# A change to a kernel

A Trainium2 kernel in raw Bass. Each change is traced through the code before it is run; then its result is given, and at the end why.

## The inputs

The reference program's inputs, by name, type and shape:

~~~text
L0_attn_x: float32 [4, 1024, 256]
L0_attn_Wq: float32 [256, 256]
L0_attn_Wk: float32 [256, 256]
L0_attn_Wv: float32 [256, 256]
L0_attn_Wf1: float32 [256, 32]
L0_attn_Wf2: float32 [32, 256]
L0_attn_Wbeta: float32 [256, 8]
L0_attn_Wog1: float32 [256, 32]
L0_attn_Wog2: float32 [32, 256]
L0_attn_norm_w: float32 [256]
L0_attn_Wo: float32 [256, 256]
L0_ffn_w1: float32 [8, 1024, 256]
L0_ffn_w2: float32 [8, 256, 512]
L0_ffn_router_w: float32 [8, 256]
~~~

## The kernel

This version passes the check below. Parts that the changes do not touch are left out, as marked.

~~~python
import numpy as np
from contextlib import ExitStack
import concourse.bass as bass
from concourse import mybir
F32 = mybir.dt.float32
I32 = mybir.dt.int32
U32 = mybir.dt.uint32
ALU = mybir.AluOpType
ACT = mybir.ActivationFunctionType
AX = mybir.AxisListType
P = 128
BATCH, SEQ, DIM = 4, 1024, 256
TOKENS = BATCH * SEQ
KCH = DIM // P
EXPERTS, INNER, TOPK = 8, 512, 2
# ... lines 16 to 30 left out
HEADS, HD = 8, 32
HQ = P // HD
CHAINS = (HEADS // HQ) * BATCH
RANK = 32
EPS = 1e-6
CT = 16
SUB = 2 * CT
UN = 16
PT = CT * UN
PASSES = SEQ // PT
GS = CT + 1
# ... lines 42 to 49 left out
FG = 2 * RANK + HEADS
def clear(nc, sems):
    nums = sorted(s.num for s in sems)
    starts = [n for i, n in enumerate(nums) if i == 0 or nums[i - 1] != n - 1]
    ends = [n for i, n in enumerate(nums) if i == len(nums) - 1 or nums[i + 1] != n + 1]
# ... lines 55 to 86 left out
    link(dve.scalar_tensor_tensor(out=tmp[:, :], in0=tmp[:, :], scalar=-0.5, in1=var[:, :], op0=ALU.mult, op1=ALU.mult))
    link(dve.scalar_tensor_tensor(out=root[:, :], in0=tmp[:, :], scalar=1.5, in1=root[:, :], op0=ALU.add, op1=ALU.mult))
class Routing:
    def __init__(self, lasting, sb, sem, banks, rw, ident, rows, slot_u):
        self.rw, self.ident = rw, ident
# ... lines 92 to 94 left out
        self.mean, self.var, self.rstd, self.dm = (sb(n, [P, GT]) for n in ("mean", "var", "rstd", "dm"))
        self.prob, self.rank, self.both, self.slot, self.pick = (
            sb(n, [P, GT, EXPERTS]) for n in ("prob", "rank", "both", "slot", "pick"))
# ... lines 98 to 102 left out
        (self.s_stat, self.s_var, self.s_ln, self.s_std, self.s_xn, self.s_tr, self.s_xt, self.s_gate, self.s_sub, self.s_exp,
         self.s_both, self.s_cnt, self.s_rows, self.s_own) = (
            sem("r_" + n) for n in "stat var ln std xn tr xt gate sub exp both cnt rows own".split())
# ... lines 106 to 123 left out
    def link(self, dve, ins):
        self.links += 1
        ins.then_inc(self.s_own, 1)
        dve.wait_ge(self.s_own, self.links)
    def stats_vector(self, dve, x, i):
        dve.bn_stats(self.stats[:, i, :], x[:, i, :]).then_inc(self.s_stat, 1)
    def moments_vector(self, dve, g):
        r = self
        def link(ins):
            r.link(dve, ins)
# ... lines 134 to 140 left out
        dve.scalar_tensor_tensor(out=r.var[:, :], in0=r.dm[:, :], scalar=0.25, in1=r.var[:, :],
                                 op0=ALU.mult, op1=ALU.add).then_inc(r.s_var, 1)
    def norm_vector(self, dve, g, x):
# ... lines 144 to 146 left out
        for i in range(GT):
            dve.tensor_scalar(r.rows[b][:, i, 0:DIM], x[:, i, :], r.mean[:, i:i + 1], r.rstd[:, i:i + 1],
                              ALU.subtract, ALU.mult).then_inc(r.s_xn, 1)
    def logits_vector(self, dve, g):
# ... lines 151 to 154 left out
        dve.tensor_tensor(r.prob[:, :, :], logits, r.tmax[:, :].unsqueeze(2).to_broadcast([P, GT, EXPERTS]), ALU.subtract).then_inc(r.s_sub, 1)
    def choose_vector(self, dve, g, meanwhile=None):
        r, b = self, g % len(self.rows)
        cube3, big = [P, GT, EXPERTS], [P, GT, EXPERTS, EXPERTS]
        def link(ins):
            r.link(dve, ins)
# ... lines 161 to 172 left out
        link(dve.tensor_reduce(r.rank[:, :, :], cube(r.beats), AX.X, ALU.add))
        dve.tensor_scalar(r.both[:, :, :], r.rank[:, :, :], float(TOPK), None, ALU.is_lt).then_inc(r.s_both, 1)
        for c in range(TOPK):
            i = dve.tensor_scalar(r.sel[:, c, :, :], r.rank[:, :, :], float(c), None, ALU.is_equal)
        link(i)
        for c in range(TOPK):
            link(dve.tensor_tensor(r.pick[:, :, :], r.sel[:, c, :, :], r.prob[:, :, :], ALU.mult))
            link(dve.tensor_reduce(r.wtop[:, c, :], r.pick[:, :, :], AX.X, ALU.add))
        link(dve.tensor_scalar(r.wtop[:, :, :], r.wtop[:, :, :], 0.5, None, ALU.mult))
        meta = [r.rows[b][:, :, DIM + i] for i in range(4)]
        dve.tensor_copy(meta[0], r.token)
        dve.tensor_tensor(meta[1], r.wtop[:, 0, :], r.wtop[:, 1, :], ALU.subtract)
        dve.tensor_copy(meta[2], r.wtop[:, 1, :])
        link(dve.tensor_tensor(r.pick[:, :, :], r.sel[:, 0, :, :], r.EXPERT.unsqueeze(1).to_broadcast(cube3), ALU.mult))
        link(dve.tensor_reduce(meta[3], r.pick[:, :, :], AX.X, ALU.add))
        link(dve.tensor_scalar(r.token, r.token, float(SEQ // GROUPS), None, ALU.add))
        if meanwhile is not None:
            meanwhile()
        dve.wait_ge(r.s_cnt, 2 * (g + 1))
        before = r.p_c[0][:, 0:GT * EXPERTS].rearrange("p (i e) -> p i e", e=EXPERTS)
        totals = r.p_c[1][:, 0:GT * EXPERTS].rearrange("p (i e) -> p e i", e=EXPERTS)
        for e in range(EXPERTS):
            i = dve.tensor_tensor_scan(r.upto[:, e, :], r.ones[:, 0:GT], totals[:, e, :], 0.0, ALU.mult, ALU.add)
        link(i)
        link(dve.tensor_tensor(r.slot[:, :, :], r.upto[:, :, :].rearrange("p e i -> p i e"), totals.rearrange("p e i -> p i e"), ALU.subtract))
        link(dve.tensor_tensor(r.slot[:, :, :], r.slot[:, :, :], before, ALU.add))
        link(dve.tensor_tensor(r.slot[:, :, :], r.slot[:, :, :], r.next[:, :].unsqueeze(1).to_broadcast(cube3), ALU.add))
        link(dve.tensor_tensor(r.next[:, :], r.next[:, :], r.upto[:, :, GT - 1], ALU.add))
        for c in range(TOPK):
            link(dve.tensor_tensor(r.pick[:, :, :], r.sel[:, c, :, :], r.slot[:, :, :], ALU.mult))
            link(dve.tensor_reduce(r.slot_f[:, c, :], r.pick[:, :, :], AX.X, ALU.add))
        dve.tensor_copy(r.slot_u[b][:, :, :], r.slot_f[:, :, :]).then_inc(r.s_rows, 1)
    def std_scalar(self, act, g):
        act.wait_ge(self.s_var, g + 1)
# ... lines 207 to 216 stand in the diff
            act.copy(r.xt[n % 2][:, :, :].rearrange("p k t -> p (k t)"), r.p_t[n % 2][:, 0:DIM]).then_inc(r.s_xt, 1)
    def choose_scalar(self, act, g):
# ... lines 219 to 225 stand in the diff
            pe.wait_ge(r.s_xt, n + 1)
            if i == 0 and g > 1:
                pe.wait_ge(r.s_sub, g - 1)
            for k in range(KCH):
                t = pe.matmul(r.p_g[g % 2][:, i * EXPERTS:(i + 1) * EXPERTS], r.xt[n % 2][:, k, :], r.rw[:, k, :], start=(k == 0), stop=(k == KCH - 1))
            t.then_inc(r.s_gate, 1)
        for i in range(GT):
            n = GT * g + i
            pe.wait_ge(r.s_xn, n + 1)
            if n >= 2:
                pe.wait_ge(r.s_xt, n - 1)
            for k in range(KCH):
                t = pe.transpose(r.p_t[n % 2][:, k * P:(k + 1) * P], r.rows[b][:, i, k * P:(k + 1) * P], r.ident[:, :])
# ... lines 239 to 244 stand in the diff
        pe.wait_ge(r.s_both, g + 1)
        if g > 0:
            pe.wait_ge(r.s_rows, g)
        flat = r.both[:, :, :].rearrange("p i e -> p (i e)")
        pe.matmul(r.p_c[0][:, 0:GT * EXPERTS], r.lower[:, :], flat, start=True, stop=True).then_inc(r.s_cnt, 1)
        pe.matmul(r.p_c[1][:, 0:GT * EXPERTS], r.ones[:, :], flat, start=True, stop=True).then_inc(r.s_cnt, 1)
def scatter(pool, rows, slot_u, xs, s_scat):
# ... lines 252 to 254 left out
class Table:
# ... lines 256 to 260 left out
    def empty(self, pool, rows, part):
        pool.memset(rows[:, :], 0.0).then_inc(self.s_zero, 1)
        pool.wait_ge(self.s_zero, 1)
        pool.tensor_scalar(rows[:, DIM:DIM + 1], part, float(TOKENS), None, ALU.add)
        pool.memset(rows[:, XW - 1:XW], -1.0).then_inc(self.s_zero, 1)
    def vector(self, dve, r, tb):
        t = self
        need = tb("need", [P, EXPERTS, TOKENS // P])
        cnt, ntile, tend, room = (tb(n, [P, EXPERTS]) for n in ("cnt", "ntile", "tend", "room"))
        done, tile_f = tb("done", [P, SLOTS, EXPERTS]), tb("tile_f", [P, SLOTS])
        def link(ins):
            r.link(dve, ins)
        dve.tensor_copy(t.tail[:, :], r.next[0:1, :]).then_inc(t.s_tail, 1)
        big = [P, EXPERTS, TOKENS // P]
        link(dve.tensor_tensor(cnt[:, :], r.next[:, :], r.FIRST, ALU.subtract))
        link(dve.tensor_tensor(need[:, :, :], cnt[:, :].unsqueeze(2).to_broadcast(big), r.STEPS.unsqueeze(1).to_broadcast(big), ALU.is_gt))
        link(dve.tensor_reduce(ntile[:, :], need[:, :, :], AX.X, ALU.add))
# ... lines 278 to 297 left out
def ffn_first(nc, tag, x_in, x1, a, xs, pool_sems):
    with ExitStack() as ctx:
# ... lines 300 to 305 left out
        psum = [ctx.enter_context(nc.psum_tensor(f"{tag}_bank{i}", [P, 512], F32)) for i in range(8)]
        ident, rw = sb("ident", [P, P]), sb("rw", [P, KCH, EXPERTS])
        wts = Weights(sb, sem)
        table = Table(sb, sem)
        with ExitStack() as rctx:
            def rb(name, shape, dt=F32):
                return sb(name, shape, dt, rctx)
            s_cst, s_init, s_copy = sem("cst"), sem("init"), sem("copy")
# ... lines 314 to 317 left out
            r = Routing(lasting, rb, sem, psum, rw, ident, [rb(f"rows{i}", [P, GT, XW]) for i in range(GROUPS)],
                        [rb(f"slot_u{i}", [P, TOPK, GT], U32) for i in range(GROUPS)])
            with nc.Block() as block:
                @block.sync
                def _(sp):
                    for g in range(GROUPS):
                        for b in range(BATCH):
                            sp.dma_start(x[g][:, 2 * b:2 * b + 2, :], x_in[b * SEQ + g * PT:b * SEQ + (g + 1) * PT, :].rearrange("(i p) d -> p i d", p=P)).then_inc(s_x[g], 16)
                        if g == 0:
                            sp.dma_start(ident[:, :], a["ident"]).then_inc(s_cst, 16)
                            sp.dma_start(rw[:, :, :], a["rwt"]).then_inc(s_cst, 16)
                            Routing.load(sp, lasting, a, s_cst)
                    for g in range(GROUPS):
                        sp.wait_ge(s_x[g], 16 * BATCH)
# ... lines 332 to 338 left out
                    sp.wait_ge(s_copy, 16 * BATCH * GROUPS)
                @block.vector
                def _(dve):
                    dve.wait_ge(s_cst, 16 * 6)
                    r.link(dve, Routing.start(dve, lasting))
                    for g in range(GROUPS + 1):
                        if g < GROUPS:
                            dve.wait_ge(s_x[g], 16 * BATCH)
# ... lines 347 to 382 left out
        experts(nc, ctx, sb, sem, psum, a, ident, table, wts, READY, xs, x1, pool_sems)
        clear(nc, sems)
def ffn_second(nc, tag, a, table, x2, out, xs, pool_sems):
    with ExitStack() as ctx:
# ... lines 387 to 392 left out
        psum = [ctx.enter_context(nc.psum_tensor(f"{tag}_bank{i}", [P, 512], F32)) for i in range(8)]
        ident, s_copy = sb("ident", [P, P]), sem("copy")
# ... lines 395 to 400 left out
        experts(nc, ctx, sb, sem, psum, a, ident, table, Weights(sb, sem), 0, xs, x2, pool_sems, copy_out)
        clear(nc, sems)
class Weights:
# ... lines 404 to 406 left out
    def load(self, sp, a, which):
        for e in which:
            if e > 0:
                sp.wait_ge(self.s, 32 * e)
            sp.dma_start(self.w1[:, e * 2048:(e + 1) * 2048].rearrange("p (k f) -> p k f", k=KCH), a["w1t"][e]).then_inc(self.s, 16)
# ... lines 412 to 414 left out
def experts(nc, ctx, sb, sem, psum, a, ident, table, wts, loaded, xs, total, pool_sems, finish=None):
# ... lines 416 to 420 left out
    first, weight, place_f = ([sb(f"{n}{i}", [P, 1]) for i in range(2)] for n in ("first", "weight", "place_f"))
    s_out = [pool_sems["out0"], pool_sems["out1"]]
# ... lines 423 to 428 left out
    s_xT, s_xTs, s_first, s_place, s_wt = sem("xT"), sem("xTs"), sem("first"), sem("place"), sem("wt")
    s_g, s_u, s_silu, s_act = sem("g"), sem("u"), sem("silu"), sem("act")
    s_now = [sem("gate_now"), sem("up_now")]
    s_y, s_ys, s_go, s_id = sem("y"), sem("ys"), sem("go"), sem("id")
    def early(m):
        return isinstance(m, int) and m < 2
    def fetch(eng, copy, m, b, half):
# ... lines 436 to 438 left out
        copy(half_now[half][b][:, :, :], src.rearrange("p e k f -> p (e k) f")).then_inc(s_now[half], 1)
    with nc.Block() as block:
        @block.sync
        def _(sp):
# ... lines 443 to 448 left out
            sp.dma_start(ident[:, :], a["ident"]).then_inc(s_id, 16)
# ... lines 450 to 462 left out
            if finish is not None:
                for b in range(2):
                    sp.wait_ge(s_out[b], 16 * (PAIRS + 1 - b))
                finish(sp)
        @block.tensor
        def _(pe):
# ... lines 469 to 475 left out
            def up(m, b, half):
                pe.wait_ge(s_now[half], m + 1)
# ... lines 478 to 487 left out
                t.then_inc(s_g if half == 0 else s_u, 1)
            def down(m, b, e):
# ... lines 490 to 496 left out
                t.then_inc(s_y, 1)
# ... lines 498 to 518 left out
        def _(act):
            def step(m, b, last=False):
# ... lines 521 to 523 left out
                act.copy(rowsT[b][:, :], p_x[b]).then_inc(s_xTs, 1)
                act.wait_ge(s_g, m + 1)
                if not early(m):
                    act.wait_ge(s_y, m - 1)
# ... lines 528 to 538 left out
        def _(dve):
            def meta(m, j, b):
# ... lines 541 to 543 left out
                dve.tensor_tensor(first[b][:, :], rows[b][:, DIM + 3:DIM + 4], table.tab_f[:, bass.ds(m, 1)], ALU.is_equal).then_inc(s_first, 1)
                dve.tensor_copy(place_f[b][:, :], rows[b][:, DIM:DIM + 1]).then_inc(s_place, 1)
                dve.wait_ge(s_first, m + 1)
                dve.scalar_tensor_tensor(out=weight[b][:, :], in0=first[b][:, :], scalar=rows[b][:, DIM + 1:DIM + 2], in1=rows[b][:, DIM + 2:DIM + 3],
                                         op0=ALU.mult, op1=ALU.add).then_inc(s_wt, 1)
            def weigh(m, j, b):
                dve.wait_ge(s_y, m + 1)
                if not early(m):
                    dve.wait_ge(s_out[b], 16 * j)
# ... lines 553 to 578 left out
        def _(pool):
            def step(m, j, b):
                pool.wait_ge(s_ys, m + 1)
                if not (isinstance(m, int) and m == 0):
                    pool.wait_ge(s_out[1 - b], 16 * j if b == 0 else 16 * j + 16)
                pool.sem_inc(s_go, 1)
                pool.indirect_dma_start(total, bass.IndirectOffsetOnAxis(ap=place[b][:, 0:1], axis=0), yout[b][:, :], None,
                                        compute_op=ALU.add).then_inc(s_out[b], 16)
# ... lines 587 to 592 left out
            for b in range(2):
                pool.wait_ge(s_out[b], 16 * (PAIRS + 1 - b))
# ... lines 595 to 608 left out
def attn(nc, x1, x2, xs, w, f_scr, table, pool_sems):
    cst = w
    with ExitStack() as ctx:
# ... lines 612 to 614 left out
        psum = [ctx.enter_context(nc.psum_tensor(f"at_bank{i}", [P, 512], F32)) for i in range(2)]
# ... lines 616 to 618 left out
        wq, wk, wv, wo = (last(n, [P, KCH, DIM]) for n in ("wq", "wk", "wv", "wo"))
        nw, rw = last("nw", [P, KCH]), last("rw", [P, KCH, EXPERTS])
        wcat = last("wcat", [P, KCH, FG])
        wrank = last("wrank", [P, DIM])
        ident, headsum, headcol = last("ident", [P, P]), last("headsum", [P, P]), last("headcol", [P, HD])
        epsk, eps4 = last("epsk", [P, 1]), last("eps4", [P, 1])
        mask = last("mask", [P, UN * GS])
        lasting = Routing.lasting(last, cst)
        k, v, gt = (last(n, [P, CHAINS, PT]) for n in ("k", "v", "gt"))
# ... lines 628 to 630 left out
        lf = ek
        fg = last("fg", [FG, BATCH * PT])
        kept_rows, kept_slots = last("kept_rows", [P, GT, XW]), last("kept_slots", [P, TOPK, GT], U32)
        xT = gt[:, :, :].rearrange("p (k c) t -> p k (c t)", k=KCH)
        S = last("S", [P, CHAINS, HD])
# ... lines 636 to 640 left out
        first_rows = {n: begin.enter_context(nc.sbuf_tensor(f"begin_{n}", [P, BATCH * PT // P, DIM], F32)) for n in ("xa", "ya")}
        first_rows["stats"] = begin.enter_context(nc.sbuf_tensor("begin_stats", [P, BATCH * PT // P, 6], F32))
        with nc.Block() as block:
            @block.sync
            def _(sp):
                for b in range(BATCH):
                    sp.dma_start(first_rows["xa"][:, 2 * b:2 * b + 2, :], token_rows(x1, b * SEQ, PT // P)).then_inc(s_x[b // 2], 16)
                for dst, src in ((wq, "wq"), (wk, "wk"), (wv, "wv"), (wo, "wo"), (wcat, "wcat"), (rw, "rwt")):
                    sp.dma_start(dst[:, :, :], w[src]).then_inc(s_w, 16)
                sp.dma_start(wrank[0:RANK, :], w["wf2"]).then_inc(s_w, 16)
                sp.dma_start(wrank[RANK:2 * RANK, :], w["wog2"]).then_inc(s_w, 16)
                sp.dma_start(wrank[2 * RANK:FG, :], cst["negsel"]).then_inc(s_w, 16)
# ... lines 653 to 658 left out
            def _(dve):
# ... lines 660 to 666 left out
                xa, stats = first_rows["xa"], first_rows["stats"]
                for h in range(2):
                    dve.wait_ge(s_x[h], 16 * BATCH // 2)
                    for i in range(h * BATCH * PT // P // 2, (h + 1) * BATCH * PT // P // 2):
                        dve.bn_stats(stats[:, i, :], xa[:, i, :]).then_inc(s_stat, 1)
# ... lines 672 to 684 left out
        def routing(sb, sem, banks):
            return Routing(lasting, sb, sem, banks, rw, ident, [kept_rows], [kept_slots])
# ... lines 687 to 693 left out
                b["xa"], b["ya"] = (sb(n, [P, BATCH * PT // P, DIM], at=z) for n in ("xa", "ya"))
                b["stats"] = sb("stats", [P, BATCH * PT // P, 6], at=z)
        def one(tag, s, nxt):
            scope, sb, sem, sems = emission(tag)
            with scope:
                b = fetched(sem)
                decays_and_triangles(nc, sb, sem, psum, s, env)
                with ExitStack() as z:
                    rows(sb, z, b, nxt is not None)
# ... lines 703 to 714 left out
QUARTERS = [(g, c) for g in range(2) for c in range(2)]
def both(t, g, c):
    return t[:, g * BATCH + 2 * c:g * BATCH + 2 * c + 2, :].rearrange("p c t -> p (c t)")
def between(nc, sb, sem, psum, prev, nxt, env, z, routing):
    (x2, xs, wq, wk, wo, wcat, wrank, ident, headsum, epsk, eps4, k, q, kb, gt, xT, fg, lf, table, pool_sems) = (
        env[n] for n in ("x2 xs wq wk wo wcat wrank ident headsum epsk eps4 k q kb gt xT fg lf table pool_sems").split())
    o, xr, xa, ya, stats = (z[n] for n in ("o", "xr", "xa", "ya", "stats"))
    ends, begins = prev is not None, nxt is not None
    NT = BATCH * PT // P
    JOBS = [(t, w, g, c) for t, w in ((k, wk), (q, wq)) for g, c in QUARTERS]
    SQUARES = [psum[i] for i in (3, 2, 0, 1)]
    def rows(t, n, b, first=0):
        return t[bass.ds(first + b * SEQ + n * PT, PT), :].rearrange("(i p) d -> p i d", p=P)
    with ExitStack() as scope:
# ... lines 729 to 736 stand in the diff
        s_fg, s_fgc, s_bt, s_beta = sem("fg"), sem("fgc"), sem("bt"), sem("beta")
        s_mm, s_ev, s_lv, s_rv = sem("mm"), sem("ev"), sem("lv"), sem("rv")
        s_y, s_sqy, s_ssy, s_ly, s_ry, s_yn, s_wo, s_out = (sem("y" + n) for n in ("y", "sq", "ss", "l", "r", "n", "wo", "out"))
        s_f, s_a, s_e, s_l, s_lf, s_zero = (sem(n) for n in ("f", "a", "e", "l", "lf", "lz"))
        s_sq, s_ss, s_n1, s_n2, s_kn, s_bb, s_kb = (sem(n) for n in ("sq", "ss", "n1", "n2", "kn", "bb", "kb"))
        r = None
        if ends:
            r = routing(lambda n, sh, dt=F32: sb("r_" + n, sh, dt, at=scope), sem, [psum[0], psum[1]] + [psum[3][:, i * P:(i + 1) * P] for i in range(4)])
            if not begins:
                empty = tb("empty", [P, XW])
        with nc.Block() as block:
            @block.sync
            def _(sp):
                stores = 0
                if ends:
                    for b in range(BATCH):
                        sp.wait_ge(s_out, 2 * b + 2)
                        sp.dma_start(rows(x2, prev, b), xr[:, 2 * b:2 * b + 2, :]).then_inc(s_st, 16)
                        stores += 16
                if not begins:
                    table.tails(sp, empty, xs, s_st)
                    stores += 16 * EXPERTS
                if stores:
                    sp.wait_ge(s_st, stores)
            @block.gpsimd
            def _(pool):
# ... lines 763 to 771 stand in the diff
                        pool.tensor_tensor(sqk[j][:, :], both(k, g, c), both(k, g, c), ALU.mult).then_inc(s_sq, 1)
                if ends:
                    if not begins:
                        table.empty(pool, empty, r.part[:, 0:1])
                        pool.wait_ge(r.s_rows, 1)
                        scatter(pool, r.rows[0], r.slot_u[0], xs, pool_sems["scat"])
                        pool.wait_ge(pool_sems["scat"], (PASSES + 1) * (16 * TOPK * GT))
            @block.tensor
            def _(pe):
                def job(j):
                    t, w, g, c = JOBS[j]
                    if j >= 3:
                        pe.wait_ge(s_ev, j - 2)
                    for kc in range(KCH):
# ... lines 786 to 811 stand in the diff
                        for kc in range(KCH):
# ... lines 813 to 826 stand in the diff
                if ends:
                    r.count_tensor(pe, 0)
                if begins:
                    for j in range(4, 8):
                        job(j)
                    for j in range(4):
                        pe.wait_ge(s_sq, j + 1)
                        pe.wait_ge(s_ev, min(j + 5, 8))
                        if j == 0 and ends:
                            pe.wait_ge(r.s_rows, 1)
                        pe.matmul(SQUARES[j][:, :], headsum[:, :], sqk[j][:, :], start=True, stop=True).then_inc(s_ss, 1)
                    pe.wait_ge(s_beta, 1)
                    for j, (g, c) in enumerate(QUARTERS):
                        pe.wait_ge(s_lf, j + 1)
                        pe.matmul(psum[4 + j][:, :], wrank[2 * RANK:FG, g * P:(g + 1) * P], fg[2 * RANK:FG, c * 512:(c + 1) * 512],
                                  start=True, stop=True).then_inc(s_bb, 1)
            @block.scalar
            def _(act):
                def job(j):
                    t, w, g, c = JOBS[j]
                    act.wait_ge(s_mm, j + 1)
                    act.activation(both(t, g, c), psum[j % 3][:, :], ACT.Silu).then_inc(s_ev, 1)
                def turn(i):
# ... lines 850 to 892 stand in the diff
                    for j in range(4):
                        act.wait_ge(s_e, j + 1)
                        act.activation(lg[j][:, :], lg[j][:, :], ACT.Ln, bias=1.0).then_inc(s_l, 1)
                    act.preload_act_table_set("silu_and_others")
                    for j in range(4):
                        job(j)
                    act.wait_ge(s_fgc, 2)
                    act.activation(fg[2 * RANK:FG, :], fg[2 * RANK:FG, :], ACT.Tanh, scale=0.5).then_inc(s_bt, 1)
# ... lines 901 to 903 left out
                    for first in (0, 2):
                        two = range(first, first + 2)
                        for j in two:
# ... lines 907 to 909 left out
                            act.activation(rn[j % 2][:, :], SQUARES[j][:, :], ACT.Ln, bias=epsk[:, 0:1]).then_inc(s_n1, 1)
                        for j in two:
                            act.wait_ge(s_n1, j + 1)
                            act.activation(rn[j % 2][:, :], rn[j % 2][:, :], ACT.Exp, scale=-0.5).then_inc(s_n2, 1)
            @block.vector
            def _(dve):
                n = [0]
                def link(ins):
# ... lines 918 to 932 stand in the diff
                    dve.tensor_tensor(dm[:, :], dm[:, :], dm[:, :], ALU.mult)
                    dve.tensor_scalar(mean[:, :], mean[:, :], 0.5, None, ALU.mult)
# ... lines 935 to 953 stand in the diff
                            dve.wait_ge(s_wo, i + 1)
                            dve.tensor_tensor(xr[:, i, :], xr[:, i, :], psum[2 + i % 2][:, 0:DIM], ALU.add).then_inc(s_out, 1)
                        if i > 0:
                            dve.wait_ge(s_out, i)
# ... lines 958 to 963 stand in the diff
                    for j in range(4):
                        log_f(j)
                if begins:
                    dve.wait_ge(s_bt, 1)
                    dve.tensor_scalar(fg[2 * RANK:FG, :], fg[2 * RANK:FG, :], 1.0, None, ALU.add).then_inc(s_beta, 1)
                    for j, (g, c) in enumerate(QUARTERS):
                        dve.wait_ge(s_n2, j + 1)
                        dve.tensor_tensor(both(k, g, c), both(k, g, c), rn[j % 2][:, :], ALU.mult).then_inc(s_kn, 1)
                        dve.wait_ge(s_kn, j + 1)
                        dve.wait_ge(s_bb, j + 1)
                        dve.tensor_tensor(both(kb, g, c), both(k, g, c), psum[4 + j][:, :], ALU.mult).then_inc(s_kb, 1)
                if ends and not begins:
                    table.vector(dve, r, tb)
def decays_and_triangles(nc, sb, sem, psum, s, env):
    (k, q, kb, qb, lf, eg, ek, mask, headcol, f_scr) = (
        env[n] for n in "k q kb qb lf eg ek mask headcol f_scr".split())
    HALVES = CHAINS // 2
    with ExitStack() as outer:
# ... lines 982 to 992 left out
        with ExitStack() as scope:
            def tb(name, shape):
                return sb(name, shape, at=scope)
            gs = [tb(f"gs{i}", [P, UN, GS]) for i in range(2)]
# ... lines 997 to 1009 left out
            s_pm, s_gx, s_gs, s_d, s_f = sem("pm"), sem("gx"), sem("gs"), sem("sub"), sem("fd")
# ... lines 1011 to 1032 left out
            with nc.Block() as block:
                @block.vector
                def _(dve):
                    def decay(n):
                        b, c = n % 2, chain(n)
                        if n < 2:
                            dve.tensor_copy(pmask[b], mask[:, 0:HG]).then_inc(s_pm, 1)
                            dve.wait_ge(s_pm, n + 1)
                        else:
                            dve.wait_ge(s_gs, n - 1)
                            dve.wait_ge(s_d, n - 1)
                        for half in range(2):
                            x = slice(half * HG, half * HG + HG)
                            i = dve.tensor_tensor_scan(psum[b][:, x], pmask[b], lf[:, c, x], 0.0, ALU.mult, ALU.add)
                        i.then_inc(s_gx, 1)
                    def differences(n):
# ... lines 1049 to 1055 left out
                        dve.wait_ge(s_f, n + 1)
                        dve.tensor_tensor(ek[:, c, :].rearrange("p (u s) -> p u s", s=GS),
                                          gs[b][:, :, CT:GS].to_broadcast([P, UN, GS]), gx[b], ALU.subtract).then_inc(s_d, 1)
# ... lines 1059 to 1090 left out
                def _(pool):
                    def two(t, c):
                        return t[:, c, :].rearrange("p (n r) -> p n r", r=2)
                    for n in range(CHAINS):
# ... lines 1095 to 1098 left out
                        both = qb[:, :, c, :].rearrange("p a (n r) -> p n a r", r=2)
                        late2 = late[:, :, :].rearrange("p a n -> p n a")
                        NB = PT // 2
                        pool.wait_ge(s_f, n + 1)
# ... lines 1103 to 1118 left out
                def _(act):
                    def factor(n):
# ... lines 1121 to 1123 left out
                        act.activation(fd[b][:, :].rearrange("p (u t) -> p u t", t=CT),
                                       lf[:, c, :].rearrange("p (u s) -> p u s", s=GS)[:, :, 1:GS], ACT.Exp).then_inc(s_f, 1)
                    def sums(n):
# ... lines 1127 to 1131 left out
                        act.copy(gs[b][:, :, :], gx[b]).then_inc(s_gs, 1)
                    def whole(n):
                        act.wait_ge(s_gs, n + 1)
                        act.activation(eg[:, chain(n), :], gs[n % 2][:, :, :].rearrange("p u s -> p (u s)"), ACT.Exp).then_inc(s_eg, 1)
# ... lines 1136 to 1146 left out
                    def top(n, half):
                        j = n // 2
                        act.wait_ge(s_At, 2 * j + half + 1)
# ... lines 1150 to 1152 left out
                    def evac(n):
                        b, c = n % 2, chain(n)
                        for half in range(2):
                            act.wait_ge(s_A, 2 * n + half + 1)
                            act.copy(a_sb[:, c * UN + half * UN // 2:c * UN + (half + 1) * UN // 2, :].rearrange("p u x -> p (u x)"),
                                     A[half][:, 0:UN // 2 * PAIR * RW]).then_inc(s_Ae, 1)
# ... lines 1159 to 1163 left out
                        act.copy(fsum[b][:, :], p_f[:, 0:UN // 4 * FE]).then_inc(s_tse, 1)
# ... lines 1165 to 1183 left out
                def _(pe):
# ... lines 1185 to 1192 left out
                    def top(n, half):
                        j = n // 2
                        if 2 * j + half >= 1:
                            pe.wait_ge(s_Ate, 2 * j + half)
                        pe.sem_inc(s_go, 1)
                        tiles(A_top, UN // 2 * half, left_top[j % 2], right_top[j % 2]).then_inc(s_At, 1)
                    for n in range(CHAINS):
                        b = n % 2
                        pe.wait_ge(s_low, n + 1)
                        for half in range(2):
                            if n >= 1:
                                pe.wait_ge(s_Ae, 2 * n - 1 + half)
                            pe.sem_inc(s_go, 1)
                            tiles(A[half], UN // 2 * half, left[b], right[b]).then_inc(s_A, 1)
# ... lines 1207 to 1219 left out
                def _(sp):
                    for n in range(CHAINS):
# ... lines 1222 to 1224 left out
                        for x in range(4):
                            sp.dma_start(f_scr[chain(n), :, x * UN // 4 * FE:(x + 1) * UN // 4 * FE],
                                         fsum[n % 2][x * HD:x * HD + HQ, :]).then_inc(s_tst[n % 2], 16)
        invert(nc, outer, sb, sem, psum, s, env, a_sb, a_top, tk, s_tk, regroup)
def pass_rows(t, n, b, first=0):
    return t[bass.ds(first + b * SEQ + n * PT, PT), :].rearrange("(i p) d -> p i d", p=P)
def invert(nc, scope, sb, sem, psum, s, env, a_sb, a_top, tk, s_tk, regroup):
    ident, ta, mask, xT, fg, wv, wrank, v, gt = (env[n] for n in "ident ta mask xT fg wv wrank v gt".split())
    def tb(name, shape):
        return sb(name, shape, at=scope)
# ... lines 1235 to 1318 left out
    with nc.Block() as block:
# ... lines 1320 to 1362 left out
        def _(act):
            def zeros(shape):
                return bass.AP(tensor=mask, offset=0, ap=[[UN * GS, P]] + [[0, n] for n in shape])
            def rest():
                for m in (1,) + SIZES:
                    blocks = HQ * SUB // (2 * m)
                    dst = bass.AP(tensor=tm, offset=m, ap=[[HQ * HS, P], [2 * m * (SUB + 1), blocks], [SUB, m], [1, m]])
                    act.copy(dst, zeros((blocks, m, m))).then_inc(s_zero, 1)
# ... lines 1371 to 1426 left out
def scan(nc, sb, sem, psum, s, env, z, nxt):
    k, q, kb, v, eg, ek, ta, S = (env[n] for n in "k q kb v eg ek ta S".split())
    o, xa, stats, s_pre, s_nxt = (z[n] for n in ("o", "xa", "stats", "pre", "nxt"))
    NT = BATCH * PT // P
# ... lines 1431 to 1433 left out
    with ExitStack() as scope:
        def tb(name, shape):
            return sb(name, shape, at=scope)
# ... lines 1437 to 1451 left out
        with nc.Block() as block:
# ... lines 1453 to 1462 left out
            def _(pool):
                for i in range(2):
                    pool.memset(vi[i][:, :, :, 0:1], 0.0).then_inc(s_pad, 1)
                def stage(u, b, first):
# ... lines 1467 to 1473 left out
                    ends = kd[b][:, :, :].rearrange("p c (t r) -> p c t r", r=2)
# ... lines 1475 to 1553 left out
            def _(dve):
                def turn(u, b):
                    dve.wait_ge(s_kd, u + 1)
                    dve.transpose(ar[b][:, :, CT:KQ], kd[b][:, :, :]).then_inc(s_kr, 1)
# ... lines 1558 to 1641 left out
~~~

## The check

Each version is built for the chip and then run in the instruction-level simulator with its race detector on. The run must end, and the outputs must be finite and agree with the reference within bounds. A version can fail by a data race, a semaphore race, a deadlock, NaN or inf, wrong values, a read of memory that it has not written, or a refusal by the build. The simulator fills memory that was never written with NaN and refuses most reads of bytes that still belong to an earlier tile.

## Change 1, to the kernel above

~~~diff
--- before.py
+++ after.py
@@ -207,10 +207,12 @@
         act.activation(self.rstd[:, :], self.var[:, :], ACT.Ln).then_inc(self.s_ln, 1)
         act.wait_ge(self.s_ln, g + 1)
         act.activation(self.rstd[:, :], self.rstd[:, :], ACT.Exp, scale=-0.5).then_inc(self.s_std, 1)
-    def turn_scalar(self, act, g):
+    def turn_scalar(self, act, g, also=None):
         r = self
         for i in range(GT):
             n = GT * g + i
+            if also is not None:
+                also(i)
             act.wait_ge(r.s_tr, n + 1)
             if n >= 2:
                 act.wait_ge(r.s_gate, n - 1)
@@ -219,7 +221,7 @@
         r = self
         act.wait_ge(r.s_sub, g + 1)
         act.activation(r.prob[:, :, :], r.prob[:, :, :], ACT.Exp).then_inc(r.s_exp, 1)
-    def gate_tensor(self, pe, g):
+    def gate_tensor(self, pe, g, also=None):
         r, b = self, g % len(self.rows)
         def gate(i):
             n = GT * g + i
@@ -239,6 +241,8 @@
             t.then_inc(r.s_tr, 1)
             if i > 0:
                 gate(i - 1)
+            if also is not None:
+                also(i)
         gate(GT - 1)
     def count_tensor(self, pe, g):
         r = self
@@ -729,8 +733,8 @@
         def tb(name, shape, dt=F32):
             return sb(name, shape, dt, at=scope)
         mean, var, rstd, dm = (tb(n, [P, NT]) for n in ("mean", "var", "rstd", "dm"))
-        sqy, ry, rn = ([tb(f"{n}{i}", [P, 512]) for i in range(2)] for n in ("sqy", "ry", "rn"))
-        sqk, lg = ([tb(f"{n}{i}", [P, 512]) for i in range(4)] for n in ("sqk", "lg"))
+        rn = [tb(f"rn{i}", [P, 512]) for i in range(2)]
+        sqy, ry, sqk, lg = ([tb(f"{n}{i}", [P, 512]) for i in range(4)] for n in ("sqy", "ry", "sqk", "lg"))
         xn = ya
         s_st = sem("st")
         s_var, s_std, s_xn, s_dve, s_tr, s_xt = (sem(n) for n in ("var", "std", "xn", "dve", "tr", "xt"))
@@ -763,9 +767,7 @@
                 if ends:
                     for j, (g, c) in enumerate(QUARTERS):
                         pool.wait_ge(s_y, j + 1)
-                        if j >= 2:
-                            pool.wait_ge(s_ssy, j - 1)
-                        pool.tensor_tensor(sqy[j % 2][:, :], both(o, g, c), both(o, g, c), ALU.mult).then_inc(s_sqy, 1)
+                        pool.tensor_tensor(sqy[j][:, :], both(o, g, c), both(o, g, c), ALU.mult).then_inc(s_sqy, 1)
                 if begins:
                     for j, (g, c) in enumerate(QUARTERS):
                         pool.wait_ge(s_ev, j + 1)
@@ -786,26 +788,37 @@
                         i = pe.matmul(psum[j % 3][:, :], w[:, kc, g * P:(g + 1) * P], xT[:, kc, c * 512:(c + 1) * 512],
                                       start=(kc == 0), stop=(kc == KCH - 1))
                     i.then_inc(s_mm, 1)
-                for j in range(4):
+                def turn(i):
+                    pe.wait_ge(s_xn, i + 1)
+                    if i >= 2:
+                        pe.wait_ge(s_xt, i - 1)
+                    for c in range(KCH):
+                        t = pe.transpose(psum[i % 2][:, c * P:(c + 1) * P], xn[:, i, c * P:(c + 1) * P], ident[:, :])
+                    t.then_inc(s_tr, 1)
+                def output(i):
+                    b, half = i // 2, i % 2
+                    if i >= 2:
+                        pe.wait_ge(s_out, i - 1)
+                    for g in range(2):
+                        t = pe.matmul(psum[2 + i % 2][:, 0:DIM], o[:, g * BATCH + b, half * P:(half + 1) * P], wo[:, g, :], start=(g == 0), stop=(g == 1))
+                    t.then_inc(s_wo, 1)
+                def forget(j):
+                    g, c = QUARTERS[j]
+                    pe.wait_ge(s_fgc, c + 1)
                     if ends:
+                        pe.wait_ge(s_ly, j + 1)
+                    pe.matmul(psum[4 + j][:, :], wrank[0:RANK, g * P:(g + 1) * P], fg[0:RANK, c * 512:(c + 1) * 512],
+                              start=True, stop=True).then_inc(s_f, 1)
+                if ends:
+                    for j in range(4):
                         pe.wait_ge(s_sqy, j + 1)
-                        pe.matmul(psum[4 + j][:, :], headsum[:, :], sqy[j % 2][:, :], start=True, stop=True).then_inc(s_ssy, 1)
-                    for i in range(2 * j, 2 * j + 2) if begins else ():
-                        pe.wait_ge(s_xn, i + 1)
-                        if i >= 2:
-                            pe.wait_ge(s_xt, i - 1)
-                        for c in range(KCH):
-                            t = pe.transpose(psum[i % 2][:, c * P:(c + 1) * P], xn[:, i, c * P:(c + 1) * P], ident[:, :])
-                        t.then_inc(s_tr, 1)
-                if ends:
+                        pe.matmul(psum[4 + j][:, :], headsum[:, :], sqy[j][:, :], start=True, stop=True).then_inc(s_ssy, 1)
                     pe.wait_ge(s_yn, 4)
-                    for i in range(NT):
-                        b, half = i // 2, i % 2
-                        if i >= 2:
-                            pe.wait_ge(s_out, i - 1)
-                        for g in range(2):
-                            t = pe.matmul(psum[2 + i % 2][:, 0:DIM], o[:, g * BATCH + b, half * P:(half + 1) * P], wo[:, g, :], start=(g == 0), stop=(g == 1))
-                        t.then_inc(s_wo, 1)
+                for i in range(NT):
+                    if ends:
+                        output(i)
+                    if begins:
+                        turn(i)
                 if begins:
                     pe.wait_ge(s_xt, NT)
                     for c in range(2):
@@ -813,14 +826,10 @@
                             t = pe.matmul(psum[c][0:FG, :], wcat[:, kc, :], xT[:, kc, c * 512:(c + 1) * 512],
                                           start=(kc == 0), stop=(kc == KCH - 1))
                         t.then_inc(s_fg, 1)
-                    pe.wait_ge(s_fgc, 2)
-                    for j, (g, c) in enumerate(QUARTERS):
-                        if ends:
-                            pe.wait_ge(s_ly, j + 1)
-                        pe.matmul(psum[4 + j][:, :], wrank[0:RANK, g * P:(g + 1) * P], fg[0:RANK, c * 512:(c + 1) * 512],
-                                  start=True, stop=True).then_inc(s_f, 1)
+                    for j in range(2 if ends else 4):
+                        forget(j)
                 if ends:
-                    r.gate_tensor(pe, 0)
+                    r.gate_tensor(pe, 0, (lambda i: forget(2 + i // 4) if i in (2, 5) else None) if begins else None)
                 if begins:
                     for j in range(4):
                         job(j)
@@ -850,43 +859,43 @@
                     act.wait_ge(s_tr, i + 1)
                     act.copy(xT[:, :, i * P:(i + 1) * P], psum[i % 2][:, 0:DIM].rearrange("p (k t) -> p k t", k=KCH)).then_inc(s_xt, 1)
                 act.preload_act_table_set("natural_log_exp_and_others")
-                if begins:
+                def root(j):
+                    act.wait_ge(s_ssy, j + 1)
+                    act.activation(ry[j][:, :], psum[4 + j][:, :], ACT.Ln, bias=eps4[:, 0:1], scale=1.0 / HD).then_inc(s_ly, 1)
+                    act.wait_ge(s_ly, j + 1)
+                    act.activation(ry[j][:, :], ry[j][:, :], ACT.Exp, scale=-0.5).then_inc(s_ry, 1)
+                def spread():
                     act.wait_ge(s_var, 1)
                     act.activation(rstd[:, :], var[:, :], ACT.Ln).then_inc(s_lv, 1)
                     act.wait_ge(s_lv, 1)
                     act.activation(rstd[:, :], rstd[:, :], ACT.Exp, scale=-0.5).then_inc(s_std, 1)
-                for j in range(4):
+                def decay(j):
+                    act.wait_ge(s_a, j + 1)
+                    act.activation(lg[j][:, :], lg[j][:, :], ACT.Exp, scale=-1.0).then_inc(s_e, 1)
+                if ends:
+                    root(0)
+                    root(1)
+                if begins:
+                    spread()
+                if ends:
+                    root(2)
+                    root(3)
+                if begins:
                     if ends:
-                        act.wait_ge(s_ssy, j + 1)
-                        if j >= 2:
-                            act.wait_ge(s_yn, j - 1)
-                        act.activation(ry[j % 2][:, :], psum[4 + j][:, :], ACT.Ln, bias=eps4[:, 0:1], scale=1.0 / HD).then_inc(s_ly, 1)
-                    if begins:
-                        if ends and j == 0:
-                            act.wait_ge(s_y, 4)
-                        turn(2 * j)
-                    if ends:
-                        act.wait_ge(s_ly, j + 1)
-                        act.activation(ry[j % 2][:, :], ry[j % 2][:, :], ACT.Exp, scale=-0.5).then_inc(s_ry, 1)
-                    if begins:
-                        turn(2 * j + 1)
-                if begins:
-                    act.wait_ge(s_fg, 1)
-                    act.copy(fg[:, 0:512], psum[0][0:FG, :]).then_inc(s_fgc, 1)
+                        act.wait_ge(s_y, 4)
+                    for i in range(NT):
+                        turn(i)
                 if ends:
                     r.std_scalar(act, 0)
                 if begins:
-                    act.wait_ge(s_fg, 2)
-                    act.copy(fg[:, 512:1024], psum[1][0:FG, :]).then_inc(s_fgc, 1)
-                    for j in range(4):
-                        act.wait_ge(s_f, j + 1)
-                        act.activation(lg[j][:, :], psum[4 + j][:, :], ACT.Abs).then_inc(s_a, 1)
+                    for c in range(2):
+                        act.wait_ge(s_fg, c + 1)
+                        act.copy(fg[:, c * 512:(c + 1) * 512], psum[c][0:FG, :]).then_inc(s_fgc, 1)
                 if ends:
-                    r.turn_scalar(act, 0)
+                    r.turn_scalar(act, 0, (lambda i: decay(i // 2 - 2) if i in (4, 6) else None) if begins else None)
                 if begins:
-                    for j in range(4):
-                        act.wait_ge(s_a, j + 1)
-                        act.activation(lg[j][:, :], lg[j][:, :], ACT.Exp, scale=-1.0).then_inc(s_e, 1)
+                    for j in range(2 if ends else 0, 4):
+                        decay(j)
                 if ends:
                     r.choose_scalar(act, 0)
                 if begins:
@@ -918,15 +927,20 @@
                     n[0] += 1
                     ins.then_inc(s_dve, 1)
                     dve.wait_ge(s_dve, n[0])
+                def steps(j):
+                    g, c = QUARTERS[j]
+                    return lf[:, g * BATCH + 2 * c:g * BATCH + 2 * c + 2, :].rearrange("p c (u s) -> p (c u) s", s=GS)[:, :, 1:GS]
                 def log_f(j):
+                    dve.wait_ge(s_l, j + 1)
+                    dve.tensor_tensor(steps(j), steps(j), lg[j][:, :].rearrange("p (u t) -> p u t", t=CT), ALU.subtract).then_inc(s_lf, 1)
+                def gated(g, c):
+                    dve.scalar_tensor_tensor(out=both(o, g, c), in0=both(gt, g, c), scalar=1.0, in1=both(o, g, c),
+                                             op0=ALU.add, op1=ALU.mult).then_inc(s_y, 1)
+                def even(j):
                     g, c = QUARTERS[j]
-                    dve.wait_ge(s_l, j + 1)
-                    dve.scalar_tensor_tensor(
-                        out=lf[:, g * BATCH + 2 * c:g * BATCH + 2 * c + 2, :].rearrange("p c (u s) -> p (c u) s", s=GS)[:, :, 1:GS],
-                        in0=psum[4 + j][:, :].rearrange("p (u t) -> p u t", t=CT), scalar=0.0,
-                        in1=lg[j][:, :].rearrange("p (u t) -> p u t", t=CT), op0=ALU.min, op1=ALU.subtract).then_inc(s_lf, 1)
-                if begins:
-                    dve.memset(lf[:, :, :].rearrange("p c (u s) -> p (c u) s", s=GS)[:, :, 0:1], 0.0)
+                    dve.wait_ge(s_ry, j + 1)
+                    dve.tensor_tensor(both(o, g, c), both(o, g, c), ry[j][:, :], ALU.mult).then_inc(s_yn, 1)
+                def variance():
                     dve.tensor_tensor(mean[:, :], stats[:, :, 1], stats[:, :, 4], ALU.add)
                     dve.tensor_tensor(dm[:, :], stats[:, :, 1], stats[:, :, 4], ALU.subtract)
                     link(dve.tensor_tensor(var[:, :], stats[:, :, 2], stats[:, :, 5], ALU.add))
@@ -935,19 +949,36 @@
                     link(dve.tensor_scalar(var[:, :], var[:, :], 1.0 / DIM, LN_EPS, ALU.mult, ALU.add))
                     dve.scalar_tensor_tensor(out=var[:, :], in0=dm[:, :], scalar=0.25, in1=var[:, :],
                                              op0=ALU.mult, op1=ALU.add).then_inc(s_var, 1)
+                def normal(first, count):
+                    for i in range(first, first + count):
+                        dve.tensor_scalar(xn[:, i, :], xa[:, i, :], mean[:, i:i + 1], rstd[:, i:i + 1],
+                                          ALU.subtract, ALU.mult).then_inc(s_xn, 1)
+                def magnitude(j):
+                    dve.wait_ge(s_f, j + 1)
+                    rank = psum[4 + j][:, :].rearrange("p (u t) -> p u t", t=CT)
+                    link(dve.tensor_scalar(steps(j), rank, 0.0, None, ALU.min))
+                    dve.scalar_tensor_tensor(out=lg[j][:, :].rearrange("p (u t) -> p u t", t=CT), in0=steps(j), scalar=-2.0, in1=rank,
+                                             op0=ALU.mult, op1=ALU.add).then_inc(s_a, 1)
                 if ends:
                     for g, c in QUARTERS:
-                        dve.scalar_tensor_tensor(out=both(o, g, c), in0=both(gt, g, c), scalar=1.0, in1=both(o, g, c), op0=ALU.add, op1=ALU.mult).then_inc(s_y, 1)
+                        gated(g, c)
+                if begins:
+                    variance()
+                if ends:
+                    even(0)
+                    even(1)
                 if begins:
                     dve.wait_ge(s_std, 1)
                     refine(dve, link, rstd, var, dm)
-                    for i in range(NT):
-                        dve.tensor_scalar(xn[:, i, :], xa[:, i, :], mean[:, i:i + 1], rstd[:, i:i + 1],
-                                          ALU.subtract, ALU.mult).then_inc(s_xn, 1)
+                    normal(0, 3)
                 if ends:
-                    for j, (g, c) in enumerate(QUARTERS):
-                        dve.wait_ge(s_ry, j + 1)
-                        dve.tensor_tensor(both(o, g, c), both(o, g, c), ry[j % 2][:, :], ALU.mult).then_inc(s_yn, 1)
+                    even(2)
+                if begins:
+                    normal(3, 2)
+                if ends:
+                    even(3)
+                if begins:
+                    normal(5, 3)
                 if ends:
                     for i in range(NT + 1):
                         if i < NT:
@@ -958,6 +989,11 @@
                             r.stats_vector(dve, xr, i - 1)
                     r.moments_vector(dve, 0)
                     r.norm_vector(dve, 0, xr)
+                if begins:
+                    dve.memset(lf[:, :, :].rearrange("p c (u s) -> p (c u) s", s=GS)[:, :, 0:1], 0.0)
+                    for j in range(4):
+                        magnitude(j)
+                if ends:
                     r.logits_vector(dve, 0)
                     r.choose_vector(dve, 0, (lambda: [log_f(j) for j in range(4)]) if begins else None)
                 else:
~~~

### Trace

1. Hunks in order.
- `turn_scalar`, `gate_tensor`: optional callback `also(i)`.
- Tiles: `sqy` and `ry` go from 2 to 4 buffers of [P,512]; `rn` stays at 2.
- Pool: `sqy[j]`, and the `s_ssy` wait is gone.
- PE: output and turn are interleaved; `forget(j)` goes to banks 4+j, two of them inside `gate_tensor`.
- ACT: `root`, `spread` and `decay` are reordered; `Abs` and the `s_yn` wait are gone.
- DVE: `magnitude` is added, `log_f` reads `steps` instead of PSUM, the `lf` memset moves, and gated, even and normal work is interleaved.

2. Space. Two more `sqy` and two more `ry` tiles make 4 × 512 × 4 = 8192 bytes per partition. `rn` (4 KiB), `sqy`, `ry`, `sqk` and `lg` (8 KiB each) come to 36 KiB. The named residents `k`, `v` and `gt` are 8 KiB each, and `xa` and `ya` likewise. Several other declarations are left out, so the total cannot be formed.

3. Pool. Does losing `pool.wait_ge(s_ssy, j - 1)` expose a buffer? Trips 0 to 3 write `sqy[0]` to `sqy[3]` once each, and PE reads `sqy[j]` after `s_sqy >= j+1`. There is no reuse. `even(j)` overwrites `o`, which Pool reads: `s_ry j+1` follows `s_ssy j+1`, which follows `s_sqy j+1`, so that read is finished.

4. ACT. Removing `act.wait_ge(s_yn, j - 1)` protected `ry[j % 2]`. With `ry[j]` each buffer is written by Ln, then Exp after `s_ly`, and read after `s_ry`. No second tenant exists. `xT` is a view of `gt`, which `gated` reads. `act.wait_ge(s_y, 4)` still precedes all eight turns, so the four reads of `gt` have completed.

5. Start of the middle emission (ends and begins), waits by hand. DVE issues four `gated` (`s_y`=4), then `variance` (`s_var`=1), then waits `s_ry` 1 and 2. Pool needs only `s_y`, and PE needs only `s_sqy` for the four `s_ssy`. ACT runs root(0), root(1), then `spread`, whose `s_var` is already coming because `variance` stands before `even(0)`. DVE then gets `s_std`, does normals 0 to 2, and waits `s_ry` 3, for which root(2) needs only PE. `s_yn` reaches 4 and all `s_xn` reach 8, without needing an output or turn.

6. PE loop. i=0: output writes bank 2, turn writes bank 0. i=1: banks 3 and 1. i=2: output waits `s_out` 1, turn waits `s_xt` 1. i=7: `s_out` 6, `s_xt` 6. DVE reaches the `s_out` loop after `normal(5, 3)`, and ACT reaches its turns after root(3). From other engines, DVE at i waits only `s_wo` i+1, and ACT only `s_tr` i+1. Neither needs the other, so the interleave progresses.

7. Banks 0 and 1 before routing. The old `pe.wait_ge(s_fgc, 2)` is removed. Could a routing transpose overwrite bank 1 while ACT copies it? `QUARTERS[0]`=(0,0) gives wait `s_fgc` 1; `QUARTERS[1]`=(0,1) gives wait 2. Both `forget` calls come before `gate_tensor`, and with begins only they come before `job(0)`. `pe.wait_ge(s_fgc, c + 1)` at j=1 closes it. It also covers the second half of `fg`.

8. Banks 4 to 7. `forget(j)` overwrites the sum of squares that root(j) reads; `s_ly >= j+1` comes from that Ln, and the Exp reads only `ry`. Later `s_bb` matmuls overwrite bank 4+j after `s_lf` j+1. That follows `s_l`, `s_e` and `s_a`, and `s_a` is on the last DVE instruction reading `rank`; the other read is linked. So the bank is free.

9. Possible cycle in routing. ACT: turn(7), `std_scalar`, two `fg` copies, then `turn_scalar`. DVE: outputs, moments, norm, memset, magnitude(0..3), logits. `std_scalar` needs the moments, and those need only outputs. DVE norm needs `s_std`, ahead of the copies. PE: forget(0), forget(1), then gate steps. Magnitude(2) needs `s_f`=3, issued at i=2 after transpose 2 and gate(1), which need routing `s_xt` up to 2; ACT trips 0 and 1 have no callback. At ACT i=4, decay(0) needs `s_a` 1, from forget(0). At i=6, decay(1) needs `s_a` 2. At PE i=5, forget(3) comes after gate(4), which needs ACT trip 4 and so only decay(0). Decays 2 and 3 follow trip 7. Indices: `2 + i // 4` gives 2 and 3; `i // 2 - 2` gives 0 and 1; `range(2, 4)` does the rest. `logits_vector` needs all gates, none of which needs anything after it on DVE.

10. The last steps. ACT `choose_scalar` waits `s_sub`, then Ln waits `s_e`; DVE `choose_vector` runs `log_f` in `meanwhile`, after `s_both` was signalled. PE jobs 0 and 1 reuse banks 0 and 1 after `gate(GT - 1)`, whose `s_xt` wait covers the last copy. No cycle.

11. Arithmetic and operands of `magnitude`. steps = min(r,0); lg = -2·steps + r. For r=3: 0+3=3; for r=-3: 6-3=3, so |r|. Then lg = ln(1+exp(-|r|)), and `log_f` gives min(r,0) minus it, the old formula. The second instruction has in0 in SBUF and in1 in PSUM, so only one PSUM tensor, as the Trainium skill's PSUM page requires. Shapes: 512/16 = 32 groups of 16; two chains × 16 groups match.

12. Same-engine hazards. The VectorE page warns that DRAIN does not make a read-after-write safe. The `steps` write is wrapped in `link`, which waits `s_dve`. `log_f` rewrites `steps` after `s_l`, downstream of `s_a`. The moved memset touches column 0 of each 17-column group, while `steps` takes `1:GS`; the bytes are disjoint. Nothing printed in this block reads that column.

13. Edge emissions. Begins only: `decay` runs `range(0, 4)`, forget 0..3 skips `s_ly`, and `log_f` sits in the else. Ends only: callbacks are None, roots and evens run in order, no `forget`. `variance` keeps its links, and `normal` covers 3+2+3 = 8 columns.

14. Weighing. The riskiest new access is the routing transpose into banks 0 and 1 after the `fg` copies, closed by `forget(1)` waiting `s_fgc` 2. The interleaved callbacks show no cycle. What stays open is the 8 KiB of growth against an unprintable total. The forecast is a pass.

Verdict before the run: it passes the check (chance of passing: 87 in 100).

### Result

The version passed the check.

## Why change 1 passed

A near version failed with a data race:

~~~text
PsumBankConflict: PSUM bank conflict (core 0): PE WRITE(at_bank0) and the earlier Activation READ(at_bank0) both use PSUM bank 0, partitions 0-31, and nothing orders them: the earlier instruction is Activation instruction #582 and engine PE is only synchronized with Activation instructions through #581.
Prior Instruction I-5918 : ACT TensorCopy wait:S[pass_fg]>=1 out=[dt.float32@at_fg_set:[[1024, 72], [1, 512]]] in=[dt.float32@at_bank0_set:[[512, 72], [1, 512]]]  update:S[pass_fgc]++1
[cut]
~~~

From that version to this one:

~~~diff
--- before.py
+++ after.py
@@ -827,9 +827,8 @@
                                           start=(kc == 0), stop=(kc == KCH - 1))
                         t.then_inc(s_fg, 1)
-                    if not ends:
-                        for j in range(4):
-                            forget(j)
+                    for j in range(2 if ends else 4):
+                        forget(j)
                 if ends:
-                    r.gate_tensor(pe, 0, (lambda i: forget(i // 2) if i % 2 == 0 else None) if begins else None)
+                    r.gate_tensor(pe, 0, (lambda i: forget(2 + i // 4) if i in (2, 5) else None) if begins else None)
                 if begins:
                     for j in range(4):
~~~

The weakest place is PSUM bank 0. PE forms the gate projection with `psum[c][0:FG, :]`, and ACT copies it out with `act.copy(fg[:, c * 512:(c + 1) * 512], psum[c][0:FG, :]).then_inc(s_fgc, 1)`. Routing is then given `psum[0], psum[1]`, and `gate_tensor` writes them. The original kernel put `pe.wait_ge(s_fgc, 2)` ahead of it; the change removes that line. Its replacement is inside `forget`: `pe.wait_ge(s_fgc, c + 1)`. `for j in range(2 if ends else 4): forget(j)` now runs j=0 (c=0, value 1) and j=1 (c=1, value 2) before `gate_tensor`, so both copies are complete.

In the near version, with `ends`, every `forget` ran in the callback. `also(i)` is called after the transposes of trip i, so trip 0 reached PE with no `s_fgc` wait ahead of it. The message names the ACT copy that waits `pass_fg` >= 1, reads `at_bank0` and increments `pass_fgc`, and a PE write of the bank. That PE write is likely the first routing transpose; the message gives no PE instruction.

The rule comes from the message and from the Trainium skill's PSUM page: two engines on one bank and quadrant must be ordered.

The trace in hindsight. The forecast was right. Step 7 decided it: it asked whether a routing transpose could overwrite a bank while ACT copies it, and closed that with the `s_fgc` waits of `forget(0)` and `forget(1)`. The bank of the routing transposes rested on left-out lines in steps 7 and 10; the near version's message confirms a PE write of bank 0 there. Step 9 leaned on unprinted lines of the norm and on the unprinted value of `GT`, and step 2 could form no space total. The pass settles that the 8192 added bytes fit and, in the simulator, that the interleaving does not hang; the chip was not run.

To carry over. When a wait moves from before a helper into a callback that the helper calls, check what the helper issues before its first callback, and which PSUM banks those instructions share with a reader that the old wait covered.
